# A change to a kernel

A Trainium2 kernel in Tile for eight cores. Each change is traced through the code before it is run; then its result is given, and at the end why.

## The inputs

From the reference program:

~~~python
kernel_name = 'mk_early_fusion_d1_tok_img1024_r4_a06761'
~~~

The reference program's inputs, by name, type and shape, before any split over the cores:

~~~text
x: bfloat16 [16, 3, 96, 96]
txt: bfloat16 [16, 77, 256]
L0_tok_ln1_g: bfloat16 [768]
L0_tok_ln1_b: bfloat16 [768]
L0_tok_W_proj: bfloat16 [768, 256]
L0_tok_b_proj: bfloat16 [256]
L0_tok_ln2_g: bfloat16 [256]
L0_tok_ln2_b: bfloat16 [256]
L0_tok_cls_token: bfloat16 [1, 1, 256]
L0_tok_pos_emb: bfloat16 [1, 37, 256]
L0_attn_w_attn: bfloat16 [768, 256]
L0_attn_w_proj: bfloat16 [256, 256]
L0_ffn_gate_w: bfloat16 [256, 8]
L0_ffn_w1: bfloat16 [8, 256, 1024]
L0_ffn_b1: bfloat16 [8, 1024]
L0_ffn_w2: bfloat16 [8, 1024, 256]
L0_ffn_b2: bfloat16 [8, 256]
~~~

## The kernel

This version passes the check below.

~~~python
import numpy as np
import ml_dtypes
import concourse.bass as bass
from concourse import mybir
BF = mybir.dt.bfloat16
F32 = mybir.dt.float32
F16 = mybir.dt.float16
U32 = mybir.dt.uint32
AF = mybir.ActivationFunctionType
ALU = mybir.AluOpType
AX = mybir.AxisListType
RANKS = ("core_a", "core_b", "hbm")
T = 114
CAP = 64
ZR = 101
NEG = -1.0e30
GROUP = [list(range(8))]
def input_shard_spec():
    return {
        "x": (RANKS, None, None, None),
        "txt": (RANKS, None, None),
        "L0_ffn_w1": (RANKS, None, None),
        "L0_ffn_b1": (RANKS, None),
        "L0_ffn_w2": (RANKS, None, None),
        "L0_ffn_b2": (RANKS, None),
    }
def _consts():
    n = np.arange(128)
    ident = np.eye(128, dtype=np.float32)
    mask = np.where(n[None, :] > n[:, None], NEG, 0.0).astype(np.float32)
    tri = (n[:, None] < n[None, :]).astype(np.float32)
    hm = (n[:, None] // 16 == np.arange(8)[None, :]).astype(np.float32)
    base = np.tile(float(CAP) * np.arange(8, dtype=np.float32), (128, 1))
    return np.concatenate([-ident, mask, tri, hm, base], 1)
def _slots():
    q, e, p = np.meshgrid(np.arange(4), np.arange(8), np.arange(16), indexing="ij")
    v = np.concatenate([(e * CAP + q * 16 + p).reshape(-1), np.arange(8)])
    return v.astype(np.float16)[None].repeat(128, 0)
def kernel(tc, ins, outs):
    nc = tc.nc
    E = mybir.EngineType
    with tc.manual_schedule(engines={E.PE, E.DVE, E.Activation, E.SP}):
        _kernel(tc, nc, ins, outs)
def _kernel(tc, nc, ins, outs):
    V, S, P, PE = nc.vector, nc.scalar, nc.gpsimd, nc.tensor
    out = outs[0]
    g = {k[3:] if k.startswith("L0_") else k: v for k, v in ins.items()}
    cmat = _consts()
    cdram = nc.inline_tensor(cmat.astype(ml_dtypes.bfloat16), "cmat")
    io_dram = nc.inline_tensor(_slots(), "slotc")
    with tc.sbuf_pool(name="sb", bufs=1) as sb, tc.psum_pool(name="ps", bufs=7) as ps, tc.psum_pool(name="pd", bufs=1) as pd:
        def bank(shape, dt=F32):
            return ps.tile(shape, dt, name="bank", tag="bank")
        def row(ap):
            return ap.rearrange("(a d) -> a d", a=1)
        S.preload_act_table_set("natural_log_exp_and_others")
        zero = sb.tile([128, 512], BF, name="zero")
        V.memset(zero[:], 0.0)
        ones = sb.tile([128, 128], BF, name="ones")
        V.memset(ones[:], 1.0)
        dummy = pd.tile([128, 512], F32, name="dummy")
        def warm(n, dep=None):
            for _ in range(n):
                rhs = zero[:] if dep is None else dep
                PE.matmul(dummy[0:128, 0 : rhs.free_size()], lhsT=zero[0 : rhs.partition_size(), 0:128], rhs=rhs, start=True, stop=True)
        x36 = sb.tile([36, 16, 6, 16], BF, name="x36")
        xw = sb.tile([36, 6, 16, 16], BF, name="xw")
        wt = sb.tile([128, 2, 3, 256], BF, name="wt")
        gb = sb.tile([128, 2, 2, 3], BF, name="gb")
        ident = sb.tile([128, 128], BF, name="ident")
        P.memset(ident[:], 1.0)
        P.affine_select(out=ident[:], in_=ident[:], pattern=[[1, 128]], compare_op=ALU.is_equal, fill=0.0, base=0, channel_multiplier=-1)
        epsT = sb.tile([128, 1], F32, name="epsT")
        P.memset(epsT[:], 1e-5)
        xc = sb.tile([128, 2, 3, 2, 64], BF, name="xc")
        xsq = sb.tile([128, 2, 3, 2, 64], BF, name="xsq")
        P.memset(xc[:], 0.0)
        P.memset(xsq[:], 0.0)
        wg = sb.tile([128, 2, 3, 256], F16, name="wg")
        hb = sb.tile([T, 2, 256], BF, name="hb")
        pb = sb.tile([T, 256], BF, name="pb")
        P.memset(pb[:], 0.0)
        cst = sb.tile([128, cmat.shape[1]], BF, name="cst")
        bpr = sb.tile([1, 256], BF, name="bpr")
        g2 = sb.tile([ZR, 256], BF, name="g2")
        wa = sb.tile([128, 6, 256], BF, name="wa")
        wp = sb.tile([128, 2, 256], BF, name="wp")
        gw = sb.tile([128, 2, 8], BF, name="gw")
        iota = sb.tile([T, 520], F16, name="iota")
        b1n = sb.tile([8, 128], BF, name="b1n")
        b2r = sb.tile([1, 256], BF, name="b2r")
        w1 = sb.tile([128, 2, 1024], BF, name="w1")
        w2 = sb.tile([128, 8, 256], BF, name="w2")
        e01 = sb.tile([1, 2], BF, name="e01")
        P.memset(e01[:, 0:1], 0.0)
        P.memset(e01[:, 1:2], 1.0)
        for c in range(3):
            (nc.sync, nc.scalar, nc.sync)[c].dma_start(out=x36[c * 12 : c * 12 + 12], in_=g["x"][:, c].rearrange("b (h i) v -> b h (i v)", i=16))
        nc.sync.dma_start(out=wt[:].rearrange("p a c e -> p a (c e)"), in_=g["tok_W_proj"].rearrange("(a p c) e -> p a (c e)", a=2, c=3))
        nc.scalar.dma_start(out=gb[:, 0], in_=g["tok_ln1_g"].rearrange("(a p c) -> p a c", a=2, c=3))
        nc.scalar.dma_start(out=gb[:, 1], in_=g["tok_ln1_b"].rearrange("(a p c) -> p a c", a=2, c=3))
        nc.scalar.dma_start(out=bpr[:], in_=row(g["tok_b_proj"]))
        nc.sync.dma_start(out=hb[37:T], in_=g["txt"].rearrange("b t d -> t b d"))
        nc.sync.dma_start(out=hb[0:1], in_=g["tok_cls_token"][0].unsqueeze(1).to_broadcast([1, 2, 256]))
        nc.sync.dma_start(out=hb[1:37], in_=g["tok_ln2_b"].rearrange("(a b d) -> a b d", a=1, b=1).to_broadcast([36, 2, 256]))
        nc.sync.dma_start(out=pb[0:37], in_=g["tok_pos_emb"][0])
        nc.sync.dma_start(out=g2[:], in_=row(g["tok_ln2_g"]).to_broadcast([ZR, 256]))
        nc.sync.dma_start(out=wa[:], in_=g["attn_w_attn"].rearrange("(j p) c -> p j c", p=128))
        nc.sync.dma_start(out=cst[:], in_=cdram[:, :])
        nc.sync.dma_start(out=wp[:], in_=g["attn_w_proj"].rearrange("(j p) c -> p j c", p=128))
        nc.sync.dma_start(out=gw[:], in_=g["ffn_gate_w"].rearrange("(k p) e -> p k e", p=128))
        nc.sync.dma_start(out=iota[:], in_=io_dram[0:T, :])
        nc.sync.dma_start(out=b1n[:], in_=g["ffn_b1"].rearrange("a (j p) -> (a j) p", p=128))
        nc.sync.dma_start(out=b2r[:], in_=g["ffn_b2"][:, :])
        nc.sync.dma_start(out=w1[:], in_=g["ffn_w1"][0].rearrange("(k p) f -> p k f", p=128))
        nc.sync.dma_start(out=w2[:], in_=g["ffn_w2"][0].rearrange("(k p) f -> p k f", p=128))
        nident = cst[:, 0:128]
        mask = cst[:, 128:256]
        tri = cst[:, 256:384]
        hm = cst[:, 384:392]
        base = cst[:, 392:400]
        warm(6)
        xv = x36[:].rearrange("p i w j -> p w i j")
        V.tensor_copy(xw[:, 0:3], xv[:, 0:3])
        S.copy(xw[:, 3:5], xv[:, 3:5])
        P.tensor_copy(xw[:, 5:6], xv[:, 5:6])
        gf = sb.tile([128, 6], F32, name="gf")
        V.tensor_copy(gf[:], gb[:, 0].rearrange("p a c -> p (a c)"))
        xt_ps = bank([128, 2, 36, 6])
        for w in range(6):
            for ih in range(2):
                PE.matmul(xt_ps[:, ih, :, w], lhsT=xw[:, w, ih * 8 : ih * 8 + 8, :].rearrange("p i j -> p (i j)"), rhs=ident[0:36, 0:36], start=True, stop=True)
        def scale_w(eng, j):
            ih, c = j // 3, j % 3
            if eng is S:
                S.mul(wg[:, ih, c, :], wt[:, ih, c, :], gf[:, j : j + 1])
            else:
                V.tensor_scalar(wg[:, ih, c, :], wt[:, ih, c, :], gf[:, j : j + 1], None, op0=ALU.mult)
        xin = xt_ps[:].rearrange("p a (c b h) w -> p (a c b) (h w)", c=3, b=2)
        V.tensor_copy(xc[:].rearrange("p a c b n -> p (a c b) n")[:, :, 1:37], xin)
        S.activation(xsq[:].rearrange("p a c b n -> p (a c b) n")[:, :, 1:37], xin, AF.Square)
        for j in (0, 1, 2, 3):
            scale_w(V, j)
        for j in (4, 5):
            scale_w(S, j)
        def tok(t, j):
            return t[:, j // 3, j % 3].rearrange("p b n -> p (b n)")[:, 0:ZR]
        su_ps = bank([ZR, 2])
        for j in range(6):
            PE.matmul(su_ps[:, 0:1], lhsT=tok(xc, j), rhs=ones[:, 0:1], start=(j == 0), stop=(j == 5))
        for j in range(6):
            PE.matmul(su_ps[:, 1:2], lhsT=tok(xsq, j), rhs=ones[:, 0:1], start=(j == 0), stop=(j == 5))
        gv_ps = bank([2, 256])
        for j in range(6):
            PE.matmul(gv_ps[:], lhsT=gb[:, :, j // 3, j % 3], rhs=wt[:, j // 3, j % 3, :], start=(j == 0), stop=False)
        PE.matmul(gv_ps[:], lhsT=e01[:], rhs=bpr[:], start=False, stop=True)
        z_ps = bank([ZR, 256])
        for j in range(6):
            PE.matmul(z_ps[:], lhsT=tok(xc, j), rhs=wg[:, j // 3, j % 3, :], start=(j == 0), stop=False)
        st = sb.tile([ZR, 8], F32, name="st")
        sr = sb.tile([ZR, 2], F16, name="sr")
        nmu, mu2, var, l1, is2, nh1, sd = (st[:, i : i + 1] for i in range(7))
        V.tensor_scalar(nmu, su_ps[:, 0:1], -1.0 / 768, None, op0=ALU.mult)
        V.tensor_tensor(mu2, nmu, nmu, op=ALU.mult)
        V.scalar_tensor_tensor(var, su_ps[:, 1:2], 1.0 / 768, mu2, op0=ALU.mult, op1=ALU.subtract)
        V.tensor_scalar(var, var, 0.0, None, op0=ALU.max)
        V.tensor_copy(sr[:, 0:1], nmu)
        S.activation(l1, var, AF.Ln, bias=epsT[0:ZR], scale=1.0)
        S.activation(sr[:, 1:2], l1, AF.Exp, scale=0.5)
        S.activation(is2, l1, AF.Exp, scale=-1.0)
        V.tensor_scalar(nh1, l1, -0.5, None, op0=ALU.mult)
        gv = sb.tile([2, 256], F16, name="gv")
        S.copy(gv[:], gv_ps[:])
        id16 = sb.tile([128, 128], F16, name="id16")
        P.tensor_copy(id16[:], ident[:])
        r_ps = bank([2, ZR], F16)
        PE.transpose(r_ps[:], sr[:], id16[0:ZR, 0:ZR])
        srT = sb.tile([2, ZR], F16, name="srT")
        V.tensor_copy(srT[:], r_ps[:])
        PE.matmul(z_ps[:], lhsT=srT[:], rhs=gv[:], start=False, stop=True)
        waT = sb.tile([128, 2, 768], BF, name="waT")
        def wa_t(half, c):
            t_ps = bank([128, 3, 128], BF)
            for jj in range(3):
                PE.transpose(t_ps[:, jj, :], wa[:, half * 3 + jj, c * 128 : c * 128 + 128], ident[:])
            return t_ps
        def wa_e(t_ps, half, c):
            S.copy(waT[:, c, half * 384 : half * 384 + 384], t_ps[:].rearrange("p a b -> p (a b)"))
        wa_ps = [(wa_t(hf, c), hf, c) for hf in range(2) for c in range(2)]
        wa_e(*wa_ps[0])
        h = sb.tile([T, 2, 256], F32, name="h")
        P.tensor_tensor(h[:], hb[:], pb[:].unsqueeze(1).to_broadcast([T, 2, 256]), op=ALU.add)
        P.memset(g2[0:1], 0.0)
        P.memset(g2[64:65], 0.0)
        bs = sb.tile([ZR, 6], F32, name="bs")
        mv = sb.tile([ZR, 4], F32, name="mv")
        V.bn_stats(bs[:], z_ps[:])
        V.bn_aggr(mv[:, 0:2], bs[:])
        S.activation(mv[:, 2:3], mv[:, 1:2], AF.Ln, bias=epsT[0:ZR], scale=is2)
        S.activation(mv[:, 3:4], mv[:, 2:3], AF.Exp, scale=-0.5, bias=nh1)
        wa_e(*wa_ps[1])
        wa_e(*wa_ps[2])
        zg = sb.tile([ZR, 256], F32, name="zg")
        V.scalar_tensor_tensor(zg[:], z_ps[:], mv[:, 0:1], g2[:], op0=ALU.subtract, op1=ALU.mult)
        xn = sb.tile([T, 2, 256], F16, name="xn")
        xnT = sb.tile([128, 2, 2, T], F16, name="xnT")
        lst = []
        for b in range(2):
            V.scalar_tensor_tensor(h[0:37, b, :], zg[64 * b : 64 * b + 37, :], mv[64 * b : 64 * b + 37, 3:4], h[0:37, b, :], op0=ALU.mult, op1=ALU.add)
            lst.append((sb.tile([T, 6], F32, name=f"lb{b}"), sb.tile([T, 4], F32, name=f"lm{b}")))
            V.bn_stats(lst[b][0][:], h[:, b, :])
            V.bn_aggr(lst[b][1][:, 0:2], lst[b][0][:])
        def rstd(mm, n):
            S.activation(mm[:, 2:3], mm[:, 1:2], AF.Ln, bias=epsT[0:n], scale=1.0)
            S.activation(mm[:, 3:4], mm[:, 2:3], AF.Exp, scale=-0.5)
        hmx = sb.tile([128, 8, T], F16, name="hmx")
        P.tensor_copy(hmx[:], hm.unsqueeze(2).to_broadcast([128, 8, T]))
        id32 = sb.tile([128, 128], F32, name="id32")
        P.tensor_copy(id32[:], ident[:])
        wpT = sb.tile([128, 2, 264], F16, name="wpT")
        wp_ps = bank([128, 2, 2, 128], BF)
        for c in range(2):
            for jj in range(2):
                PE.transpose(wp_ps[:, c, jj, :], wp[:, jj, c * 128 : c * 128 + 128], ident[:])
        cm_ps = bank([128, 8])
        for k in range(2):
            PE.matmul(cm_ps[:], lhsT=ones[:], rhs=gw[:, k, :], start=(k == 0), stop=(k == 1))
        xt = []
        for b in range(2):
            rstd(lst[b][1], T)
            V.tensor_scalar(xn[:, b, :], h[:, b, :], lst[b][1][:, 0:1], lst[b][1][:, 3:4], op0=ALU.subtract, op1=ALU.mult)
            t_ps = bank([128, 2, 128], F16)
            for c in range(2):
                PE.transpose(t_ps[:, c, 0:T], xn[:, b, c * 128 : c * 128 + 128], id16[0:T, 0:T])
            xt.append(t_ps)
        wa_e(*wa_ps[3])
        gwc = sb.tile([128, 2, 8], F32, name="gwc")
        gwb = sb.tile([128, 2, 8], F16, name="gwb")
        qT = sb.tile([128, 2, 2, T], F16, name="qT")
        kT = sb.tile([128, 2, 2, T], F16, name="kT")
        kx = sb.tile([128, 2, 2, 8, T], F16, name="kx")
        va = sb.tile([T, 2, 16, 17], F16, name="va")
        P.memset(va[:, :, :, 16:17], 1.0)
        for b in range(2):
            V.tensor_copy(xnT[:, :, b, :], xt[b][:, :, 0:T])
            k_ps = bank([128, 2, T])
            for hc in range(2):
                for c in range(2):
                    PE.matmul(k_ps[:, hc, :], lhsT=waT[:, c, 256 + hc * 128 : 384 + hc * 128], rhs=xnT[:, c, b], start=(c == 0), stop=(c == 1))
            S.copy(kT[:, b], k_ps[:])
            q_ps = bank([128, 2, T])
            for hc in range(2):
                for c in range(2):
                    PE.matmul(q_ps[:, hc, :], lhsT=waT[:, c, hc * 128 : hc * 128 + 128], rhs=xnT[:, c, b], start=(c == 0), stop=(c == 1))
            S.mul(qT[:, b], q_ps[:], 0.25)
        def mk_kx(b, hc):
            V.tensor_tensor(kx[:, b, hc], kT[:, b, hc].unsqueeze(1).to_broadcast([128, 8, T]), hmx[:], op=ALU.mult)
        def vmat(b):
            v_ps = bank([T, 256])
            for c in range(2):
                PE.matmul(v_ps[:], lhsT=xnT[:, c, b, :], rhs=waT[:, c, 512:768], start=(c == 0), stop=(c == 1))
            S.copy(va[:, b, :, 0:16], v_ps[:].rearrange("p (h d) -> p h d", h=16))
        mx = sb.tile([T, 2, 4, 4], BF, name="mx")
        pT = sb.tile([T, 2, 16, T], F16, name="pT")
        pM = sb.tile([T, 2, 16, T], F16, name="pM")
        on = sb.tile([T, 2, 256], F16, name="on")
        rec = sb.tile([T, 2, 16], F32, name="rec")
        oT = sb.tile([128, 2, 2, T], F16, name="oT")
        h2 = sb.tile([T, 2, 256], F32, name="h2")
        lg = sb.tile([T, 2, 8], F32, name="lg")
        hl = sb.tile([T, 2, 8], F32, name="hl")
        hT = sb.tile([128, 2, 2, T], F32, name="hT")
        def pass1(b, qd):
            hc, e0 = qd // 2, (qd % 2) * 4
            s_ps = bank([T, 4, T])
            PE.matmul(s_ps[:], lhsT=ident[0:T, 0:T], rhs=mask[0:T, 0:T].unsqueeze(1).to_broadcast([T, 4, T]), start=True, stop=False)
            PE.matmul(s_ps[:], lhsT=qT[:, b, hc, :], rhs=kx[:, b, hc, e0 : e0 + 4, :], start=False, stop=True)
            V.tensor_reduce(mx[:, b, qd, :], s_ps[:], axis=AX.X, op=ALU.max)
        def pass2(b, qd):
            hc, e0 = qd // 2, (qd % 2) * 4
            st_ps = bank([T, 4, T])
            for e in range(4):
                PE.matmul(st_ps[:, e, :], lhsT=kx[:, b, hc, e0 + e, :], rhs=qT[:, b, hc, :], start=True, stop=False)
                PE.matmul(st_ps[:, e, :], lhsT=mx[:, b, qd, e : e + 1].to_broadcast([T, T]), rhs=nident[0:T, 0:T], start=False, stop=True)
            sl = slice(qd * 4, qd * 4 + 4)
            S.activation(pT[:, b, sl, :], st_ps[:], AF.Exp)
            P.affine_select(out=pM[:, b, sl, :], in_=pT[:, b, sl, :], pattern=[[0, 4], [1, T]], compare_op=ALU.is_ge, fill=0.0, base=0, channel_multiplier=-1)
        def pv(b, qd, o_ps):
            for e in range(4):
                hh = qd * 4 + e
                PE.matmul(o_ps[:, hh, :], lhsT=pM[:, b, hh, :], rhs=va[:, b, hh, :], start=True, stop=True)
        def norm(b, o_ps):
            V.reciprocal(rec[:, b, :], o_ps[:, :, 16])
            V.tensor_tensor(on[:, b, :].rearrange("p (h d) -> p h d", h=16), o_ps[:, :, 0:16], rec[:, b, :].unsqueeze(2).to_broadcast([T, 16, 16]), op=ALU.mult)
        def proj(b):
            t_ps = bank([128, 2, 128], F16)
            for c in range(2):
                PE.transpose(t_ps[:, c, 0:T], on[:, b, c * 128 : c * 128 + 128], id16[0:T, 0:T])
            S.copy(oT[:, b], t_ps[:, :, 0:T])
            y_ps = bank([T, 264])
            for c in range(2):
                PE.matmul(y_ps[:], lhsT=oT[:, b, c, :], rhs=wpT[:, c, :], start=(c == 0), stop=(c == 1))
            return y_ps
        def h_logits(b):
            t_ps = bank([128, 2, 128])
            for c in range(2):
                PE.transpose(t_ps[:, c, 0:T], h[:, b, c * 128 : c * 128 + 128], id32[0:T, 0:T])
            S.copy(hT[:, b], t_ps[:, :, 0:T])
        def h_logits2(b):
            l_ps = bank([T, 8])
            for c in range(2):
                PE.matmul(l_ps[:], lhsT=hT[:, b, c, :], rhs=gwc[:, c, :], start=(c == 0), stop=(c == 1))
            V.tensor_copy(hl[:, b, :], l_ps[:])
        mk_kx(0, 0)
        vmat(0)
        pass1(0, 0)
        mk_kx(0, 1)
        pass1(0, 1)
        vmat(1)
        for k in range(2):
            V.scalar_tensor_tensor(gwc[:, k, :], cm_ps[:], -1.0 / 256, gw[:, k, :], op0=ALU.mult, op1=ALU.add)
        V.tensor_copy(gwb[:], gwc[:])
        pass1(0, 2)
        S.copy(wpT[:, :, 0:256], wp_ps[:].rearrange("p c a b -> p c (a b)"))
        h_logits(0)
        pass2(0, 0)
        pass1(0, 3)
        mk_kx(1, 0)
        pass2(0, 1)
        wg_ps = bank([128, 2, 8])
        for c in range(2):
            for k in range(2):
                PE.matmul(wg_ps[:, c, :], lhsT=wp[:, k, c * 128 : c * 128 + 128], rhs=gwb[:, k, :], start=(k == 0), stop=(k == 1))
        V.tensor_copy(wpT[:, :, 256:264], wg_ps[:])
        h_logits2(0)
        pass1(1, 0)
        pass2(0, 2)
        mk_kx(1, 1)
        pass1(1, 1)
        h_logits(1)
        pass2(0, 3)
        o0 = bank([T, 16, 17])
        pv(0, 0, o0)
        pass1(1, 2)
        pv(0, 1, o0)
        h_logits2(1)
        pass2(1, 0)
        pv(0, 2, o0)
        pass1(1, 3)
        pass2(1, 1)
        pv(0, 3, o0)
        norm(0, o0)
        pass2(1, 2)
        o1 = bank([T, 16, 17])
        pv(1, 0, o1)
        y0 = proj(0)
        pass2(1, 3)
        pv(1, 1, o1)
        m8 = sb.tile([T, 2, 8], F32, name="m8")
        ix = sb.tile([T, 2, 8], U32, name="ix")
        ef = sb.tile([T, 2], F32, name="ef")
        oh = sb.tile([T, 2, 8], BF, name="oh")
        D = sb.tile([T, 2, 512], F16, name="D")
        xn2 = sb.tile([T, 2, 256], F16, name="xn2")
        rk = sb.tile([T, 2], F32, name="rk")
        junk = sb.tile([T, 2, 8], F32, name="junk")
        pr = sb.tile([T, 2, 4], F32, name="pr")
        sm = [sb.tile([T, 4], F32, name=f"sm{b}") for b in range(2)]
        sbn = [sb.tile([T, 6], F32, name=f"sbn{b}") for b in range(2)]
        def route(b, y_ps):
            V.tensor_tensor(lg[:, b, :], y_ps[:, 256:264], hl[:, b, :], op=ALU.add)
            V.max(m8[:, b, :], lg[:, b, :])
            V.max_index(ix[:, b, :], m8[:, b, :], lg[:, b, :])
            V.tensor_tensor(h2[:, b, :], y_ps[:, 0:256], h[:, b, :], op=ALU.add)
            V.tensor_copy(ef[:, b : b + 1], ix[:, b, 0:1])
            V.tensor_scalar(oh[:, b, :], iota[:, 512:520], ef[:, b : b + 1], None, op0=ALU.is_equal)
            V.bn_stats(sbn[b][:], h2[:, b, :])
            V.bn_aggr(sm[b][:, 0:2], sbn[b][:])
            rstd(sm[b], T)
        def slots(b):
            c_ps = bank([T, 8])
            PE.matmul(c_ps[:], lhsT=ones[0:1, 0:T], rhs=base[0:1, :], start=True, stop=False)
            if b == 1:
                PE.matmul(c_ps[:], lhsT=ones[0:T, 0:T], rhs=oh[:, 0, :], start=False, stop=False)
            PE.matmul(c_ps[:], lhsT=tri[0:T, 0:T], rhs=oh[:, b, :], start=False, stop=True)
            V.scalar_tensor_tensor(junk[:, b, :], c_ps[:], 1.0, oh[:, b, :], op0=ALU.mult, op1=ALU.mult, accum_out=rk[:, b : b + 1])
            V.tensor_scalar(D[:, b, :], iota[:, 0:512], rk[:, b : b + 1], None, op0=ALU.is_equal)
            V.tensor_scalar(xn2[:, b, :], h2[:, b, :], sm[b][:, 0:1], sm[b][:, 3:4], op0=ALU.subtract, op1=ALU.mult)
        def prob(b):
            V.scalar_tensor_tensor(pr[:, b, 0:1], m8[:, b, 0:1], -1.0, sm[b][:, 3:4], op0=ALU.mult, op1=ALU.mult)
            S.activation(junk[:, b, :], lg[:, b, :], AF.Exp, bias=pr[:, b, 0:1], scale=sm[b][:, 3:4], accum_out=pr[:, b, 1:2])
            V.reciprocal(pr[:, b, 2:3], pr[:, b, 1:2])
        xd = sb.tile([128, 8, 2, 4, 16], F16, name="xd")
        d_ps = [None, None]
        def dispatch(b):
            for c in range(2):
                if b == 0:
                    d_ps[c] = bank([128, 4, 8, 16])
                PE.matmul(d_ps[c][:], lhsT=xn2[:, b, c * 128 : c * 128 + 128], rhs=D[:, b, :], start=(b == 0), stop=(b == 1))
        U = sb.tile([128, 2, 4, T], F16, name="U")
        def u_t(b):
            u_ps = bank([128, 4, T], F16)
            for q in range(4):
                PE.transpose(u_ps[:, q, :], D[:, b, q * 128 : q * 128 + 128], id16[0:T, 0:T])
            return u_ps
        route(0, y0)
        pv(1, 2, o1)
        pv(1, 3, o1)
        norm(1, o1)
        slots(0)
        y1 = proj(1)
        dispatch(0)
        route(1, y1)
        prob(0)
        slots(1)
        prob(1)
        dispatch(1)
        for c in range(2):
            src = d_ps[c][:].rearrange("p q e s -> p e q s")
            if c == 0:
                V.tensor_copy(xd[:, :, c], src)
            else:
                S.copy(xd[:, :, c], src)
        for b in range(2):
            V.tensor_copy(U[:, b], u_t(b)[:])
        bt_ps = bank([128, 8], BF)
        PE.transpose(bt_ps[:], b1n[:], ident[0:8, 0:8])
        b1 = sb.tile([128, 8], F32, name="b1")
        V.tensor_copy(b1[:], bt_ps[:])
        xr = sb.tile([128, 8, 2, 64], F16, name="xr")
        yd = sb.tile([128, 4, 256], BF, name="yd")
        yr = sb.tile([128, 4, 256], BF, name="yr")
        fin = [sb.tile([T, 256], BF, name=f"fin{b}") for b in range(2)]
        allf = [sb.tile([T, 8, 256], BF, name=f"allf{b}") for b in range(2)]
        with tc.collective(replica_groups=GROUP, shared_outs=[xr[:], yr[:], allf[0][:], allf[1][:]], sems=4) as cc:
            s1, s2, s3, s4 = cc.sems
            n1 = cc.remote_dma_broadcast_einops(
                xr[:].rearrange("p r k c -> p r (k c)"), xd[:].rearrange("p r k q c -> p r (k q c)"), remote_sem=s1, rearrange="R p S c -> S p R c"
            )
            cc.wait_inc(s1, n1, acquire=[xr[:]])
            hT2 = sb.tile([128, 8, 4, 8, 16], BF, name="hT2")
            ya = [bank([128, 256]) for _ in range(4)]
            for q in range(4):
                PE.matmul(ya[q][:], lhsT=ones[0:1, :], rhs=b2r[:], start=True, stop=False)
            warm(4, xd[:, :, 0])
            def second(f, q):
                PE.matmul(ya[q][:], lhsT=hT2[:, f, q].rearrange("a r p -> a (r p)"), rhs=w2[:, f, :], start=False, stop=(f == 7))
            for f in range(8):
                f_ps = bank([128, 8, 4, 16])
                for k in range(2):
                    PE.matmul(f_ps[:], lhsT=w1[:, k, f * 128 : f * 128 + 128], rhs=xr[:, :, k, :], start=(k == 0), stop=(k == 1))
                S.activation(hT2[:, f].rearrange("a q r p -> a r q p"), f_ps[:], AF.Gelu, bias=b1[:, f : f + 1])
                if f >= 2:
                    for q in range(4):
                        second(f - 2, q)
            for q in range(4):
                second(6, q)
            for q in range(4):
                second(7, q)
            for q in range(4):
                if q % 2 == 0:
                    V.tensor_copy(yd[:, q, :], ya[q][:])
                else:
                    S.copy(yd[:, q, :], ya[q][:])
            n2 = cc.remote_dma_broadcast_einops(yr[:], yd[:], remote_sem=s2, rearrange="R (S p) q c -> S (R p) q c")
            cc.wait_inc(s2, n2, acquire=[yr[:]])
            warm(4, hT2[:, 7])
            for b in range(2):
                c_ps = bank([T, 256])
                for q in range(4):
                    PE.matmul(c_ps[:], lhsT=U[:, b, q, :], rhs=yr[:, q, :], start=(q == 0), stop=(q == 3))
                V.scalar_tensor_tensor(fin[b][:], c_ps[:], pr[:, b, 2:3], h2[:, b, :], op0=ALU.mult, op1=ALU.add)
                sem = (s3, s4)[b]
                n3 = cc.remote_dma_broadcast_einops(allf[b][:], fin[b][:], remote_sem=sem, repeat="R p c -> S p R c")
            for b in range(2):
                cc.wait_inc((s3, s4)[b], n3, acquire=[allf[b][:]])
        ov = out.rearrange("(r b) t d -> t b r d", b=2)
        nc.sync.dma_start(out=ov[:, 0], in_=allf[0][:])
        nc.scalar.dma_start(out=ov[:, 1], in_=allf[1][:])
~~~

## The check

Each version is built for the chip and then run in the instruction-level simulator with its race detector on. The run must end, and the outputs must be finite and agree with the reference within bounds. A version can fail by a data race, a semaphore race, a deadlock, NaN or inf, wrong values, a read of memory that it has not written, or a refusal by the build. The simulator fills memory that was never written with NaN and refuses most reads of bytes that still belong to an earlier tile. Tile gives a tile its slot at its first write; tiles of one tag take their slots in the order in which the code first writes them, while other ready work may be reordered; a deadlock over slots is found when the kernel is built.

## Change 1, to the kernel above

~~~diff
--- before.py
+++ after.py
@@ -2,6 +2,7 @@
 import ml_dtypes
 import concourse.bass as bass
 from concourse import mybir
+from concourse.replica_groups import get_cc_xor_peer_info
 BF = mybir.dt.bfloat16
 F32 = mybir.dt.float32
 F16 = mybir.dt.float16
@@ -217,6 +218,9 @@
         P.tensor_copy(hmx[:], hm.unsqueeze(2).to_broadcast([128, 8, T]))
         id32 = sb.tile([128, 128], F32, name="id32")
         P.tensor_copy(id32[:], ident[:])
+        allf = [sb.tile([T, 8, 256], BF, name=f"allf{b}") for b in range(2)]
+        for b in range(2):
+            P.memset(allf[b][:, 1:8, :], 0.0)
         wpT = sb.tile([128, 2, 264], F16, name="wpT")
         wp_ps = bank([128, 2, 2, 128], BF)
         for c in range(2):
@@ -430,8 +434,6 @@
         xr = sb.tile([128, 8, 2, 64], F16, name="xr")
         yd = sb.tile([128, 4, 256], BF, name="yd")
         yr = sb.tile([128, 4, 256], BF, name="yr")
-        fin = [sb.tile([T, 256], BF, name=f"fin{b}") for b in range(2)]
-        allf = [sb.tile([T, 8, 256], BF, name=f"allf{b}") for b in range(2)]
         with tc.collective(replica_groups=GROUP, shared_outs=[xr[:], yr[:], allf[0][:], allf[1][:]], sems=4) as cc:
             s1, s2, s3, s4 = cc.sems
             n1 = cc.remote_dma_broadcast_einops(
@@ -469,11 +471,17 @@
                 c_ps = bank([T, 256])
                 for q in range(4):
                     PE.matmul(c_ps[:], lhsT=U[:, b, q, :], rhs=yr[:, q, :], start=(q == 0), stop=(q == 3))
-                V.scalar_tensor_tensor(fin[b][:], c_ps[:], pr[:, b, 2:3], h2[:, b, :], op0=ALU.mult, op1=ALU.add)
-                sem = (s3, s4)[b]
-                n3 = cc.remote_dma_broadcast_einops(allf[b][:], fin[b][:], remote_sem=sem, repeat="R p c -> S p R c")
-            for b in range(2):
-                cc.wait_inc((s3, s4)[b], n3, acquire=[allf[b][:]])
+                V.scalar_tensor_tensor(allf[b][:, 0, :], c_ps[:], pr[:, b, 2:3], h2[:, b, :], op0=ALU.mult, op1=ALU.add)
+            for arm in tc.SwitchCoreId([mybir.EngineType.Pool], n=512):
+                me = arm.logical % 8
+                if me:
+                    to = get_cc_xor_peer_info(arm.logical, me, node_id_4=arm.node_id_4)
+                    for b, sem in enumerate((s3, s4)):
+                        cc.remote_dma(allf[b][:, me, :], allf[b][:, 0, :], remote_sem=sem, pid=to.peer_pid, routing_id=to.peer_routing_id, dma_engine_mask=to.peer_dma_mask)
+                else:
+                    masks = [get_cc_xor_peer_info(arm.logical ^ r, r, node_id_4=arm.node_id_4).peer_dma_mask for r in range(1, 8)]
+                    for b, sem in enumerate((s3, s4)):
+                        cc.wait_inc(sem, sum(m.bit_count() for m in masks), acquire=[allf[b][:]])
         ov = out.rearrange("(r b) t d -> t b r d", b=2)
         nc.sync.dma_start(out=ov[:, 0], in_=allf[0][:])
         nc.scalar.dma_start(out=ov[:, 1], in_=allf[1][:])
~~~

### Trace

1. The hunks in order.
 - Import: adds `get_cc_xor_peer_info`.
 - After `id32`: `allf` is declared earlier, and Pool zero-fills `allf[b][:, 1:8, :]`, 7 of 8 slots on 114 partitions, for b = 0 and 1.
 - Before the collective: `fin` and the old `allf` declaration go.
 - Tail: VectorE writes its result to `allf[b][:, 0, :]`. The two broadcasts on s3 and s4 and their waits go. A Pool switch over core ids sends slot 0 to a peer when `me != 0`, and waits on s3 and s4 when `me == 0`.
 - The two DMAs to `out` are unchanged.

2. Names and space. `allf` exists before `shared_outs=[xr[:], yr[:], allf[0][:], allf[1][:]]`, and no printed line still reads `fin`. `sb` has `bufs=1` and each tile has its own name, so moving the declaration adds no slot. Removing `fin` frees 2 × 512 B per partition. Space only shrinks.

3. The memset. Pool writes 7 × 256 bf16 elements in SBUF, and no PSUM operand is involved. Its neighbours are `P.tensor_copy(id32[:], ident[:])` before it and the `va` ones fill after it, which touch other tiles. The Trainium skill warns that consecutive GpSimd instructions are no barrier between the Q7 cores when one reads another core's partitions. The memset reads nothing, so that hazard does not arise.

4. Can a peer's write land in core 0's slot before core 0's memset and then be erased? A peer sends after `V.scalar_tensor_tensor(allf[b][:, 0, :], ...)`, which needs `c_ps`, hence `yr`, hence `cc.wait_inc(s2, n2, acquire=[yr[:]])`. The full count on s2 includes core 0's send of `yd`. That send comes inside the collective, which names `allf` as a shared output after the memset was traced. The tile's earlier write therefore precedes the release of the buffer to peers.

5. Final arithmetic. For b = 0 four matmuls accumulate q = 0..3 into one bank with `start=(q == 0)`, then VectorE reads `c_ps`, `pr[:, 0, 2:3]` and `h2[:, 0, :]`. For b = 1 the next `bank` tile is used. Only the output address changed. Slot 0 is contiguous bf16 in SBUF and the operand shapes stay [114, 256]. VectorE has one PSUM tensor input, as the hardware requires.

6. The peer numbers. On logical core 3, `me` = 3 and the XOR peer is 3 ^ 3 = 0; the destination is slot 3 there. On core 7 the peer is 7 ^ 7 = 0, slot 7. On core 1 it is core 0, slot 1. For logical 11, `me` = 3 and 11 ^ 3 = 8, the first core of its own eight. Slots 1..7 each have one remote writer, and slot 0 at the root is written only by VectorE. No two remote writers overlap.

7. The waits. The root forms seven masks with `arm.logical ^ r` and `r`, the same pair that sender r uses with `arm.logical` and `me`. Both sides name the same mask. If one remote DMA adds one per engine in its mask, each of s3 and s4 reaches the sum exactly. b = 0 uses s3 and b = 1 uses s4, so no transfer of one batch can meet the other's wait. The Trainium skill does not say how `remote_dma` counts; the code's popcount matches an engine-wise count.

8. Removed waits. Formerly every core had `cc.wait_inc((s3, s4)[b], n3, acquire=[allf[b][:]])`. Now only the root has it. On a non-root core nobody sends into its `allf`, so its s3 and s4 stay unused there and no wait hangs. Its output DMA reads slot 0 from VectorE and slots 1..7 from the memset; Tile orders both local writes. All bytes are written, so neither a NaN nor an unwritten read follows.

9. Read against read on a non-root core: the remote DMA reads `allf[b][:, 0, :]` while `nc.sync.dma_start(out=ov[:, 0], in_=allf[0][:])` also reads it. These two reads do not conflict.

10. What reaches `out`? `ov = out.rearrange("(r b) t d -> t b r d", b=2)` maps slot r to batch rows 2r and 2r+1. At core 0 slot 0 is rank 0 and slot r is rank r, so all 16 rows are right. At core 3 slot 0 holds core 3's own result, stored as rows 0 and 1, whose place belongs to rank 0. Slots 1..7 hold zeros, stored as rows 2..15. Its rows 6 and 7, which should carry its result, are zero.

11. Does any line restrict the output to core 0? `input_shard_spec` names inputs only; no printed declaration makes `out` a root-only result. The two output DMAs stand outside the switch and run on every core. In the earlier code `repeat="R p c -> S p R c"` gave each core all eight slots, so each copy of `out` was complete. The line that selects which copies are compared is not printed. If only core 0's is compared, steps 4 to 9 leave no fault; if all are, seven copies fail by far more than rounding.

12. Weighing. Ordering, counts, addresses and operands close on the printed lines. The zero fill keeps the other cores finite but not equal to the reference. The certain printed effect is that seven of eight cores store a misplaced slot 0 and fourteen zero rows, so the forecast is finite wrong values. The main doubt is a comparison that reads core 0 alone, under which the version would pass.

Verdict before the run: it gives wrong values (chance of passing: 45 in 100).

### Result

The version passed the check.

## Why change 1 passed

A near version read memory that it had not written, or went out of bounds:

~~~text
concourse.bass_interp.WorkerFailure: Worker process crashed during simulation: 2 (exit code 1), 3 (exit code 1), 4 (exit code 1), 5 (exit code 1), 6 (exit code 1), 7 (exit code 1), 8 (exit code 1)
Worker 2 raised RuntimeError: Attempt to read data for sbuf tensor allf0_647 (id: 86) accessed memory that's partially uninitialized
(The other workers' errors are in this exception's `raised`, and on stderr.)
~~~

From that version to this one:

~~~diff
--- before.py
+++ after.py
@@ -219,4 +219,7 @@
         id32 = sb.tile([128, 128], F32, name="id32")
         P.tensor_copy(id32[:], ident[:])
+        allf = [sb.tile([T, 8, 256], BF, name=f"allf{b}") for b in range(2)]
+        for b in range(2):
+            P.memset(allf[b][:, 1:8, :], 0.0)
         wpT = sb.tile([128, 2, 264], F16, name="wpT")
         wp_ps = bank([128, 2, 2, 128], BF)
@@ -432,5 +435,4 @@
         yd = sb.tile([128, 4, 256], BF, name="yd")
         yr = sb.tile([128, 4, 256], BF, name="yr")
-        allf = [sb.tile([T, 8, 256], BF, name=f"allf{b}") for b in range(2)]
         with tc.collective(replica_groups=GROUP, shared_outs=[xr[:], yr[:], allf[0][:], allf[1][:]], sems=4) as cc:
             s1, s2, s3, s4 = cc.sems
~~~

The riskiest place is the pair of output DMAs, which sit outside the switch and run on every core: `nc.sync.dma_start(out=ov[:, 0], in_=allf[0][:])` reads all eight slots. On a core other than the group's first, no peer sends into `allf`, and VectorE writes only `allf[b][:, 0, :]`. `P.memset(allf[b][:, 1:8, :], 0.0)` writes the remaining seven slots.

The near version differs only by that memset and the place of the `allf` declaration. Its run stopped with workers 2 to 8 crashed; the one error printed, worker 2's, calls `allf0_647` "partially uninitialized". Worker 1 is not listed, which fits the root, whose slots the peers fill. The reading access is not named. The only other read of `allf` there, the remote send, takes slot 0, which VectorE has written, so the output DMA is left. The deciding rule, that a read may not meet unwritten bytes, comes from the check and the message.

On the root, `cc.wait_inc(..., acquire=[allf[b][:]])` only announces a count; the later read of `allf` after the join waits for it, so all seven slots have landed. The other arms announce nothing, and the join pads them up.

Those cores' `out` copies still hold a misplaced slot 0 and zeros. Since the version passed, the comparison evidently did not require them to match; likely only the first core's copy is compared.

On a chip. No chip run of this version is shown, and a pass in the simulator leaves that open.

The trace in hindsight. Steps 1 to 9 met the real risks, though step 4 argued partly on a ground that no printed line gives and step 8 partly on unsound grounds, and step 8 named the line that the near version lacks. Step 12 went wrong: from "the certain printed effect is that seven of eight cores store a misplaced slot 0" it made wrong values the forecast. It leaned on every core's `out` being compared, while it named the opposite as its main doubt. Step 10's facts about those copies stand.

The printed code hinted at the other reading, though no printed line decides it: the `else` arm gathers by rank on one core only, with slot r for rank r, and the zero fill serves only cores whose result is otherwise incomplete. That is a gather to a root, whose copy is complete. Step 11 weighed this possibility and left it open.

Step 8 treats the waits as instructions; `cc.wait_inc` holds no engine, and it is the output read that waits. Its statement that s3 and s4 stay unused on a non-root core is false too: the read after the join waits there for the root arm's count, and nothing hangs because the join pads both semaphores up to it. In step 4 the argument that a shared output named after the memset orders it rests on no printed line. What does show it is that the detector reported no race in this run.

To carry over. When an all-core broadcast becomes a gather to one core while the output DMAs still run on all, check that every core has written each slot that those DMAs read, and treat a complete root copy beside zero-filled others as a possible deliberate root-only result.
